# A change to a kernel

A Trainium2 kernel in raw Bass. Each change is traced through the code before it is run; then its result is given, and at the end why.

## The kernel

This version passes the check below. Parts that the changes do not touch are left out, as marked.

~~~python
import numpy as np
import concourse.bass as bass
from concourse import mybir
# ... lines 4 to 9 stand in the diff
P = 128
FEAT = 32
EMB = 10
HID = 16
MOUT = 8
HEADS = 4
EPS = 1e-5
TANH_GAIN = 1.593
PW_S = 0.17677669529663687
PW_V = 0.25
BIG = float(1 << 20)
FAR = 1.0e30
def build_gnn(nc, x, src, dst, attr10, attr3, weight, W1, W2, Wq, Wk, Wv, Wout, out):
    N = x.shape[0]
    E = src.shape[0]
    T = -(-E // P)
    T = -(-T // 28) * 28
    TAIL = E - (P - 1) * T
    assert 0 < TAIL <= T and T % 28 == 0
    GA = 7
    NGA = T // GA
    ITA = NGA // 2
    GB = 4
# ... lines 33 to 41 stand in the diff
    DREM = N - P * RPP
    assert 0 < DLAST < DR and DREM <= P and NGA % 2 == 0
    agg = nc.dram_tensor("agg_rows", [N, FEAT], F32, kind="Internal").ap()
    ctx = ExitStack()
    with ctx:
        def sb(name, shape, dt=F32):
            return ctx.enter_context(nc.sbuf_tensor(name, shape, dt))
        def pb(name, cols=512):
            return ctx.enter_context(nc.psum_tensor(name, [P, cols], F32))
        def sem(name):
            return ctx.enter_context(nc.semaphore(name))
        idx = sb("idx", [P, 2, T + 28], I32)
# ... lines 54 to 58 left out
        dstf = sb("dstf", [P, T])
        same = sb("same", [P, T + 1])
# ... lines 61 to 64 left out
        msg = sb("msg", [P, T, FEAT])
        run = sb("run", [P, T + 1, FEAT])
        back = sb("back", [P, T, FEAT])
        x1d = xsd[:, :, 1, :]
        h1d = msg
# ... lines 70 to 81 stand in the diff
        taken_a = {0: 0, 1: 0}
        def in_a(layer, *dims):
            n, at = int(np.prod(dims)), taken_a[layer]
            taken_a[layer] += n
            assert taken_a[layer] <= 4 * HEADS * T
            v = area_a[:, at:at + n]
            names = "abc"[:len(dims)]
            return v.rearrange(f"p ({' '.join(names)}) -> p {' '.join(names)}", **dict(zip(names, dims))) \
                if len(dims) > 1 else v
        emb = in_a(0, T, EMB)
        unit = in_a(0, T, 3)
        wn = in_a(0, T)
        score = in_a(1, HEADS, T)
# ... lines 95 to 101 stand in the diff
            n, at = int(np.prod(dims)), taken_b[layer]
            taken_b[layer] += n
            assert taken_b[layer] <= AREA, taken_b
            v = area_b[0:parts, at:at + n]
            names = "abcd"[:len(dims)]
            return v.rearrange(f"p ({' '.join(names)}) -> p {' '.join(names)}", **dict(zip(names, dims))) \
                if len(dims) > 1 else v
        raw = in_b(0, 2, GA, 2, FEAT)
# ... lines 110 to 124 stand in the diff
        q1s = in_b(1, NSB, GB, FEAT)
        h1s = in_b(1, NSB, GB, FEAT)
        hprod = in_b(1, GB, HEADS, FEAT)
        h1d_blk = in_b(1, P)
        h1dT = in_b(1, P)
        ytmp = in_b(1, GB, FEAT)
        yfirst = in_b(1, GB, FEAT)
        first_far = in_b(1, T)
        last_far = in_b(1, T)
# ... lines 134 to 137 left out
        idx_ring = sb("idx_ring", [P, 2, 2, GA], I32)
# ... lines 139 to 141 left out
        row_ring = sb("row_ring", [P, 2, GA, FEAT])
        NST = 2 * GA + DR
        stat = sb("stat", [P, 4, NST])
# ... lines 145 to 153 left out
        ends = sb("ends", [P, 2, FEAT])
        endT = sb("endT", [FEAT, 2, P])
# ... lines 156 to 163 stand in the diff
        wtop = T * FEAT
        wqk = msg_flat[:, wtop - 96:wtop].rearrange("p (a f) -> p a f", a=3)
# ... lines 166 to 169 left out
        turnA = pb("turnA")
        turnB = pb("turnB")
        tens = [pb("tens0", 1024), pb("tens1", 1024)]
        spare = pb("spare")
        s_pad = sem("pads_set")
        s_edges = sem("edges_loaded")
# ... lines 176 to 182 stand in the diff
        s_gsb = sem("folded_weights_on_sbuf")
        s_gbd = sem("block_weights_loaded")
        s_flags = sem("partition_flags_ready")
        s_id0 = sem("identity_zeroed")
# ... lines 187 to 193 stand in the diff
        s_cross = sem("crossing_flags_ready")
        s_crossT = sem("crossing_flags_turned")
        s_istg = sem("indices_staged")
# ... lines 197 to 199 left out
        s_rawa = sem("raw_read_by_scalar")
        s_cen = sem("centred")
# ... lines 202 to 208 stand in the diff
        s_hps = sem("hidden_product_ready")
        s_hid = sem("hidden_ready")
        s_turn = sem("channels_turned")
        s_turned = sem("turned_channels_on_sbuf")
        s_tens = sem("tensor_product_ready")
        s_tfree = sem("tensor_product_read")
        s_outs = sem("outputs_summed")
        s_tanh = sem("gates_ready")
        s_run = sem("running_sums_ready")
# ... lines 218 to 261 left out
        s_hold = {e: sem(f"held_{e}") for e in ("act", "dve", "pe", "pool", "sp")}
        def hold(eng, name, *waits):
            for s, v in waits:
                eng.wait_ge(s, v)
            eng.sem_inc(s_hold[name], 1)
        def full(ap, dims):
            return ap.to_broadcast(dims)
# ... lines 269 to 276 left out
            eng.dma_start(dest[P - 1:P, 0:TAIL * w], v).then_inc(s, 16)
            return 48
# ... lines 279 to 285 stand in the diff
            edge_loads(sp, dst_i[:, :], dst, s_edges)
            edge_loads(sp, idx[:, 0, :], src, s_edges)
            border = dst[0:(P - 1) * T].rearrange("(p n) -> p n", n=T)[:, T - 1:T]
            sp.dma_start(edge_i[1:P, 0:1], border, allow_slow_non_contiguous=True).then_inc(s_edges, 16)
            border = dst[T:(P - 1) * T].rearrange("(p n) -> p n", n=T)[:, 0:1]
            sp.dma_start(edge_i[0:P - 2, 1:2], border, allow_slow_non_contiguous=True).then_inc(s_edges, 16)
            sp.dma_start(edge_i[P - 2:P - 1, 1:2],
                         dst[(P - 1) * T:(P - 1) * T + 1].rearrange("(p n) -> p n", n=1)).then_inc(s_edges, 16)
            edge_loads(sp, unit[:, :, :].rearrange("p t c -> p (t c)"), attr3, s_feat)
            edge_loads(sp, wn, weight, s_feat)
            edge_loads(sp, emb[:, :, :].rearrange("p t c -> p (t c)"), attr10, s_feat)
# ... lines 297 to 301 left out
                return ap[:, bass.ds(g * (DR * FEAT), n * FEAT)]
            def slot(b, n):
# ... lines 304 to 309 stand in the diff
            sp.dma_start(agg[ZC * P * ZR:ZC * P * ZR + P * ZREST, :].rearrange("(p a) f -> p (a f)", p=P),
                         zeros[:, 0:ZREST * FEAT]).then_inc(s_zfill, 16)
            sp.dma_start(agg[N - ZREM:N, :], zeros[0:ZREM, 0:FEAT]).then_inc(s_zfill, 16)
            def store(g, b, n):
                hold(sp, "sp", (s_ddone, g + 1))
                sp.dma_start(chunk(orows, g, n), slot(b, n)).then_inc(s_dst, 16)
            with sp.Fori(0, ITA - 2) as i:
                for b in range(2):
                    g = i * 2 + b
                    store(g, b, DR)
                    hold(sp, "sp", (s_dst, (g + 1) * 16))
                    sp.dma_start(slot(b, DR), chunk(xrows, g + 2, DR)).then_inc(s_xl[b], 16)
            store(NGA - 4, 0, DR)
            sp.wait_ge(s_dst, (NGA - 3) * 16)
            sp.dma_start(slot(0, DR), chunk(xrows, NGA - 2, DR)).then_inc(s_xl[0], 16)
            store(NGA - 3, 1, DR)
            sp.wait_ge(s_dst, (NGA - 2) * 16)
            sp.dma_start(slot(1, DLAST), chunk(xrows, NGA - 1, DLAST)).then_inc(s_xl[1], 16)
            sp.dma_start(xin[0:DREM, 1, DLAST, :], x[P * RPP:N, :]).then_inc(s_xl[1], 16)
            store(NGA - 2, 0, DR)
            store(NGA - 1, 1, DLAST)
            sp.dma_start(out[P * RPP:N, :], xin[0:DREM, 1, DLAST, :]).then_inc(s_dst, 16)
            sp.wait_ge(s_dst, (NGA + 1) * 16)
        @block.gpsimd
        def _(pool):
            nc.gpsimd.memset(ident[:], 0.0).then_inc(s_id0, 1)
# ... lines 336 to 341 stand in the diff
                    for side in range(2):
                        nc.gpsimd.indirect_dma_start(
                            raw[:, b, t, side, :], None, x,
                            bass.IndirectOffsetOnAxis(ap=idx_ring[:, b, side, t:t + 1], axis=0)
                        ).then_inc(s_gath[b], 16)
            def scatters(g, b):
                hold(pool, "pool", (s_rows, g + 1))
                for t in range(GA):
                    nc.gpsimd.indirect_dma_start(
                        agg, bass.IndirectOffsetOnAxis(ap=sidx_ring[:, b, t:t + 1], axis=0),
                        row_ring[:, b, t, :], None, bounds_check=N - 1, oob_is_err=False
                    ).then_inc(s_scat, 16)
            def scattered(g):
                pool.wait_ge(s_scat, (g + 1) * (16 * GA))
                pool.sem_inc(s_rfree, 1)
            pool.sem_inc(s_rfree, 2)
# ... lines 358 to 383 left out
            pool.wait_ge(s_dst, (NGA + 1) * 16)
            pool.sem_inc(s_ofree, NSB)
            def out_scatters(i, first):
                for s in range(NSB):
                    k = i * NSB + s
                    if not first:
                        pool.wait_ge(s_osc[s], i * (16 * GB))
                        pool.sem_inc(s_ofree, 1)
                    hold(pool, "pool", (s_orow, k + 1), (s_sstg, k + 1))
                    for t in range(GB):
                        nc.gpsimd.indirect_dma_start(
                            out, bass.IndirectOffsetOnAxis(ap=sidx_ring_b[:, s, t:t + 1], axis=0),
                            out_ring[:, s, t, :], None, bounds_check=N - 1, oob_is_err=False
# ... lines 397 to 401 left out
            nc.gpsimd.indirect_dma_start(out, bass.IndirectOffsetOnAxis(ap=fixidx[:, 0:1], axis=0),
                                         fixrow[:], None, bounds_check=N - 1, oob_is_err=False
                                         ).then_inc(s_last, 16)
            for s in range(NSB):
                pool.wait_ge(s_osc[s], ITB * 16 * GB)
# ... lines 407 to 432 stand in the diff
            assert len(loads) == N_LOADS
            def stage_indices(g, b):
# ... lines 435 to 444 stand in the diff
            nc.scalar.copy(wqkvT, turnA[0:FEAT, 0:3 * P].rearrange("p (a e) -> p a e", a=3)).then_inc(s_wTs, 1)
            act.wait_ge(s_gps, 1)
            nc.scalar.activation(gu[:, 0, :], turnB[0:FEAT, 0:P], ACT.Copy, scale=float(FEAT) ** -0.5)
            nc.scalar.activation(gu[:, 1, :], turnB[0:FEAT, P:2 * P], ACT.Copy,
                                 scale=1.0 / HEADS).then_inc(s_gsb, 1)
# ... lines 450 to 453 left out
            def cols(ap, start, n, axis_len=None):
                return ap[:, start:start + n] if isinstance(start, int) else ap[:, bass.ds(start, n)]
# ... lines 456 to 461 stand in the diff
            def squares(n, gathered, dense):
                act.wait_ge(s_cen, n)
                if gathered:
                    nc.scalar.activation(pos, cen.rearrange("p (t s) f -> p t s f", s=2), ACT.Relu)
                    last = nc.scalar.activation(sqr, cen, ACT.Square)
                if dense:
                    last = nc.scalar.activation(dsqr[:], dcen[:], ACT.Square)
                last.then_inc(s_sq, 1)
            def deviation(n):
                act.wait_ge(s_var, n)
                nc.scalar.activation(stat[:, 2, :], stat[:, 1, :], ACT.Sqrt, bias=eps[:, 0:1],
                                     scale=1.0 / FEAT).then_inc(s_std, 1)
            def hidden(g, b):
                act.wait_ge(s_embT, g + 1)
                nc.scalar.copy(embT, small[0:GA * EMB, 0:P]).then_inc(s_embS, 1)
# ... lines 477 to 497 stand in the diff
                if not last:
                    take_rows(g + 1, 1 - b, i + 1 + b)
# ... lines 500 to 505 stand in the diff
            with act.Fori(0, ITA - 1) as i:
                for b in range(2):
# ... lines 508 to 511 left out
            nc.scalar.activation(back[:], msg[:], ACT.Square).then_inc(s_dq, 1)
            act.wait_ge(s_dv, 1)
            nc.scalar.activation(seg_f[:, 2, :], seg_f[:, 1, :], ACT.Sqrt, bias=eps[:, 0:1],
                                 scale=1.0 / FEAT).then_inc(s_dd, 1)
            def stage_src(k, s):
                return nc.scalar.copy(idx_ring_b[:, s, :],
                                      idx[:, 0, k * GB:(k + 1) * GB] if isinstance(k, int)
                                      else idx[:, 0, bass.ds(k * GB, GB)]).then_inc(s_istgb, 1)
            for s in range(NSB):
                stage_src(s, s)
            def sources(i, s, turn):
                k = i * NSB + s
                hold(act, "act", (s_gb[s], turn * (16 * GB)))
# ... lines 525 to 527 left out
            def stage_dst(k):
                return nc.scalar.copy(h1d_blk.rearrange("p (t f) -> p t f", f=FEAT),
                                      cols(h1d, k * GB, GB)).then_inc(s_hdB, 1)
# ... lines 531 to 533 left out
            def layer1(i, s, last):
                k = i * NSB + s
                act.wait_ge(s_hdT, k + 1)
                nc.scalar.copy(h1dT, turnA[:, 0:P]).then_inc(s_hdS, 1)
# ... lines 538 to 544 left out
                nc.scalar.activation(stat_b[:, s, 2, :], stat_b[:, s, 1, :], ACT.Sqrt, bias=eps[:, 0:1],
                                     scale=1.0 / FEAT).then_inc(s_bd, 1)
                hold(act, "act", (s_hsT, k + 1))
                nc.scalar.copy(h1sT[:, k, :] if isinstance(k, int) else h1sT[:, bass.ds(k, 1), :],
                               turnB[:, 0:P] if isinstance(k, int) else turnB[:, None, 0:P]).then_inc(s_hsS, 1)
# ... lines 550 to 556 left out
            with act.Fori(0, ITB) as i:
                for s in range(NSB):
                    k = i * NSB + s
                    hold(act, "act", (s_vused, k + 1))
                    nc.scalar.copy(h1sT_ring[:, s:s + 1].rearrange("p s t f -> p s (t f)"),
                                   h1sT[:, bass.ds(k, 1), :]).then_inc(s_hvB, 1)
                    hold(act, "act", (s_ofree, k + 1))
# ... lines 564 to 570 stand in the diff
            mm.then_inc(s_wT, 1)
            pe.wait_ge(s_wTs, 1)
            for h in range(HEADS):
                w = slice(h * FEAT, (h + 1) * FEAT)
                nc.tensor.matmul(turnB[0:FEAT, w], wqkvT[:, 0, w], wqkvT[:, 1, w], start=True, stop=True)
                mm = nc.tensor.matmul(turnB[0:FEAT, P + h * FEAT:P + (h + 1) * FEAT], wqkvT[:, 2, w], wout,
                                      start=True, stop=True)
            mm.then_inc(s_gps, 1)
            pe.wait_ge(s_cross, 1)
            for a in range(3):
                mm = nc.tensor.transpose(small[0:FEAT, a * P:(a + 1) * P], crossing[:, a, :], ident[:])
            mm.then_inc(s_crossT, 1)
# ... lines 583 to 589 stand in the diff
                pe.wait_ge(s_embB, g + 1)
                nc.tensor.transpose(small[0:GA * EMB, 0:P], emb_blk[:, b], ident[:]).then_inc(s_embT, 1)
                pe.wait_ge(s_embS, g + 1)
# ... lines 593 to 615 stand in the diff
                for b in range(2):
                    products(i * 2 + b, b)
                    prepare(i * 2 + b + 1, 1 - b)
            products(NGA - 2, 0)
            prepare(NGA - 1, 1)
            products(NGA - 1, 1)
            def cross(n, done):
                pe.wait_ge(s_ends, done + 1)
                nc.tensor.transpose(small[0:n, 0:P], ends[:, 0, 0:n], ident[:])
                nc.tensor.transpose(small[0:n, P:2 * P], ends[:, 1, 0:n], ident[:]).then_inc(s_endT, 1)
                pe.wait_ge(s_carT, done + 1)
                nc.tensor.transpose(small[:, 2 * P:2 * P + n], carryT[0:n, 0, :], ident[0:n, 0:n])
                nc.tensor.transpose(small[:, 2 * P + FEAT:2 * P + FEAT + n], carryT[0:n, 1, :],
                                    ident[0:n, 0:n]).then_inc(s_car, 1)
# ... lines 630 to 633 left out
            with pe.Fori(0, ITB) as i:
                for s in range(NSB):
# ... lines 636 to 638 left out
                    nc.tensor.transpose(turnA[:, 0:P], h1d_blk, ident[:]).then_inc(s_hdT, 1)
# ... lines 640 to 643 left out
                    nc.tensor.transpose(turnB[:, 0:P], h1s[:, s].rearrange("p t f -> p (t f)"),
                                        ident[:]).then_inc(s_hsT, 1)
# ... lines 646 to 657 left out
        def _(dve):
            v = nc.vector
            def cols(ap, start, n):
                return ap[:, start:start + n] if isinstance(start, int) else ap[:, bass.ds(start, n)]
            def spread(ap, axis, dims):
                full = [slice(None)] * (len(ap.shape) + 1)
                full[axis] = None
                return ap[tuple(full)].to_broadcast(dims)
            q = slice(96, P)
            v.memset(idx[:], 0)
            v.memset(edge_i[:], -1)
            v.memset(dst_i[q, TAIL:T], int(BIG))
            v.memset(unit[q, TAIL:T, :], 1.0)
            v.memset(wn[q, TAIL:T], 0.0)
# ... lines 672 to 679 stand in the diff
            v.memset(eps[:], EPS)
            v.memset(same[:], 0.0)
# ... lines 682 to 695 stand in the diff
            v.tensor_tensor(crossing[:, 0, 0:1], edge_f[:, 0:1], dstf[:, 0:1], ALU.is_equal)
            v.tensor_tensor(crossing[:, 1, 0:1], dstf[:, T - 1:T], edge_f[:, 1:2], ALU.is_equal)
            v.drain()
            v.tensor_copy(crossing[:, 2, :], first_run[:, T - 1:T].to_broadcast([P, FEAT]))
            v.tensor_copy(crossing[:, 0, 1:FEAT], crossing[:, 0, 0:1].to_broadcast([P, FEAT - 1]))
            v.tensor_copy(crossing[:, 1, 1:FEAT], crossing[:, 1, 0:1].to_broadcast([P, FEAT - 1])).then_inc(s_cross, 1)
            goes_on = same_far
            v.tensor_copy(goes_on[:, 0:T - 1], same[:, 1:T])
# ... lines 704 to 709 left out
            v.scalar_tensor_tensor(sidx[:], goes_on[:, 0:T], BIG, dstf[:], ALU.mult, ALU.add)
            v.scalar_tensor_tensor(fixidx[:], fixrow[:, 0:1], BIG, dstf[:, 0:1], ALU.mult, ALU.add)
            dve.wait_ge(s_feat, 16 * 9)
            v3 = msg_flat[:, 0:3 * T].rearrange("p (t c) -> p t c", c=3)
            v.tensor_tensor(v3, unit, unit, ALU.mult)
            v.tensor_scalar(wn, wn, TANH_GAIN, None, ALU.mult)
            v.drain()
            v.tensor_reduce(dstf[:], v3, AX, ALU.add).then_inc(s_vsq, 1)
# ... lines 718 to 728 left out
            v.reciprocal(dstf[:], same_far[:, 0:T])
# ... lines 730 to 742 stand in the diff
            def centre(b_next, turn, g, b, dense_wait):
                if b_next is not None:
                    hold(dve, "dve", (s_gath[b_next], turn * (16 * 2 * GA)))
                    rows = raw[:, b_next].rearrange("p t s f -> p (t s) f")
                    v.tensor_reduce(stat[:, 0, 0:NG2], rows, AX, ALU.add)
                if g is not None:
                    hold(dve, "dve", (s_xl[b], dense_wait))
                    v.tensor_reduce(stat[:, 0, NG2:NST], xin[:, b], AX, ALU.add)
                v.drain()
                v.tensor_scalar(stat[:, 3, :], stat[:, 0, :], 1.0 / FEAT, None, ALU.mult)
                v.drain()
                if b_next is not None:
                    last = v.tensor_tensor(cen, rows, spread(stat[:, 3, 0:NG2], 2, [P, NG2, FEAT]), ALU.subtract)
                    last.then_inc(s_rawd, 1)
                if g is not None:
                    last = v.tensor_tensor(dcen[:], xin[:, b], spread(stat[:, 3, NG2:NST], 2, [P, DR, FEAT]),
                                           ALU.subtract)
                v.drain().then_inc(s_cen, 1)
            def variance(n, gathered, dense):
                dve.wait_ge(s_sq, n)
                if gathered:
                    last = v.tensor_reduce(stat[:, 1, 0:NG2], sqr, AX, ALU.add)
                if dense:
# ... lines 766 to 793 stand in the diff
                v.drain()
                v.tensor_tensor(vmix, vmix, outs[:, :, 3 * MOUT:].rearrange("p t (k w) -> p t w k", k=3), ALU.add)
# ... lines 796 to 811 stand in the diff
                v.drain()
            def layer0(i, b, last):
                g = i * 2 + b
                wait = (i + 1) * 16
                if last:
# ... lines 817 to 841 stand in the diff
            layer0(ITA - 1, 0, False)
            layer0(ITA - 1, 1, True)
            v.drain()
            for f in range(FEAT):
                v.tensor_tensor_scan(back[:, ::-1, f], same[:, T:0:-1], msg[:, ::-1, f], 0.0, ALU.mult, ALU.add)
            def cross(n, done, far):
# ... lines 848 to 874 left out
            v.tensor_tensor(fixrow[:], back[:, 0, :], carry[:, 0, :], ALU.add).then_inc(s_fix, 1)
# ... lines 876 to 893 left out
            v.tensor_tensor(msg[:], x1d, spread(s3, 2, [P, T, FEAT]), ALU.subtract).then_inc(s_dc, 1)
            dve.wait_ge(s_dq, 1)
            v.tensor_reduce(s1, back[:], AX, ALU.add).then_inc(s_dv, 1)
# ... lines 897 to 903 left out
            dve.sem_inc(s_agread, NSB)
            dve.sem_inc(s_qfree, 1)
            def source_rows(i, s, turn):
# ... lines 907 to 916 left out
                v.tensor_tensor(c1s[:, s], x1s[:, s], spread(stat_b[:, s, 3, :], 2, [P, GB, FEAT]),
                                ALU.subtract).then_inc(s_bc, 1)
            source_rows(0, 0, 1)
            def scores(i, s, last):
# ... lines 921 to 927 left out
                v.tensor_reduce(stat_b[:, s, 1, :], q1s[:, s], AX, ALU.add).then_inc(s_bv, 1)
# ... lines 929 to 935 left out
                v.tensor_tensor(hprod, tens[s % 2][:, 0:GB * P].rearrange("p (t h f) -> p t h f", t=GB, h=HEADS),
                                spread(h1s[:, s], 2, [P, GB, HEADS, FEAT]), ALU.mult).then_inc(s_qfree, 1)
# ... lines 938 to 964 left out
            v.tensor_tensor(seg_b, score, seg_m, ALU.subtract).then_inc(s_sm, 1)
# ... lines 966 to 989 left out
            dve.sem_inc(s_vfree, 1)
            dve.sem_inc(s_vused, NSB)
            with dve.Fori(0, ITB) as i:
                for s in range(NSB):
                    k = i * NSB + s
                    hold(dve, "dve", (s_v, k + 1))
                    v.tensor_tensor(hprod, tens[s % 2][:, 0:GB * P].rearrange("p (t h f) -> p t h f", t=GB, h=HEADS),
                                    score[:, :, bass.ds(k * GB, GB)].rearrange("p h t -> p t h")[:, :, :, None]
                                    .to_broadcast([P, GB, HEADS, FEAT]), ALU.mult).then_inc(s_vfree, 1)
# ... lines 999 to 1036 left out
~~~

## The check

Each version is built for the chip and then run in the instruction-level simulator with its race detector on. The run must end, and the outputs must be finite and agree with the reference within bounds. A version can fail by a data race, a semaphore race, a deadlock, NaN or inf, wrong values, a read of memory that it has not written, or a refusal by the build. The simulator fills memory that was never written with NaN and refuses most reads of bytes that still belong to an earlier tile.

## Change 1, to the kernel above

~~~diff
--- before.py
+++ after.py
@@ -4,6 +4,7 @@
 from contextlib import ExitStack
 F32 = mybir.dt.float32
 I32 = mybir.dt.int32
+BF16 = mybir.dt.bfloat16
 ALU = mybir.AluOpType
 ACT = mybir.ActivationFunctionType
 AX = mybir.AxisListType.X
@@ -33,9 +34,10 @@
     NSB = 7
     NGB = T // GB
     ITB = NGB // NSB
-    CH = 2 * FEAT + 2 * MOUT
-    OUTS = 6 * MOUT
-    HALF = HID // 2 * OUTS
+    SC = 4 * MOUT
+    VU = 2 * MOUT
+    OG = 3 * MOUT
+    OUTS = 2 * OG
     RPP = N // P
     DR = -(-RPP // NGA)
     DLAST = RPP - (NGA - 1) * DR
@@ -70,12 +72,14 @@
         base = run
         h1sT = back[:, :, :].rearrange("p t f -> p (t f)").rearrange("p (k e) -> p k e", e=P)
         prod = back[:, :, :].rearrange("p t f -> p (t f)")[:, 0:GA * HID * OUTS].rearrange(
-            "p (t j o) -> p t j o", t=GA, o=OUTS)
+            "p (b j o) -> p b j o", b=2 * GA, o=OG)
         ident = sb("ident", [P, P])
         eps = sb("eps", [P, 1])
         wscale = sb("wscale", [P, 1])
         w1bd = sb("w1bd", [GA * EMB, GA * HID])
-        w2r = sb("w2r", [CH, HID, OUTS])
+        w_s = sb("w2_scalar_stack", [4 * SC, 2, HID, OG], BF16)
+        w_v = sb("w2_vector_stack", [6 * VU, HID, MOUT], BF16)
+        identb = sb("identb", [P, P], BF16)
         gbd = sb("gbd", [P, GB, P])
         ubd = sb("ubd", [P, GB, P])
         area_a = sb("features_or_scores", [P, 4 * HEADS * T])
@@ -95,7 +99,7 @@
         seg_f = in_a(1, HEADS, T)
         seg_b = in_a(1, HEADS, T)
         seg_m = in_a(1, HEADS, T)
-        AREA = 5920
+        AREA = 7832
         area_b = sb("working_buffers", [P, AREA])
         taken_b = {0: 0, 1: 0}
         def in_b(layer, *dims, parts=P):
@@ -110,15 +114,26 @@
         cen = in_b(0, GA * 2, FEAT)
         sqr = in_b(0, GA * 2, FEAT)
         pos = in_b(0, GA, 2, FEAT)
-        chan = in_b(0, GA, CH)
-        vprod = in_b(0, GA, 2 * MOUT, 3)
+        val_s = in_b(0, GA, SC)
+        val_v = in_b(0, GA, 3, VU)
+        stack_s = in_b(0, GA * 4 * SC // 2).bitcast(BF16).rearrange("p (t a c) -> p t a c", t=GA, a=4)
+        stack_v = in_b(0, GA * 3 * 6 * VU // 2).bitcast(BF16).rearrange("p (t a c) -> p t a c", t=GA * 3, a=6)
+        rest_s = sqr.rearrange("p n f -> p (n f)")[:, 0:GA * SC].rearrange("p (t c) -> p t c", c=SC)
+        rest_v = cen.rearrange("p n f -> p (n f)")[:, 0:GA * 3 * VU].rearrange("p (t c) -> p t c", c=VU)
+        vprod = pos.rearrange("p t s f -> p (t s f)")[:, 0:GA * 3 * VU].rearrange(
+            "p (t u k) -> p t u k", t=GA, k=3)
         emb_blk = in_b(0, 2, GA * EMB)
         embT = in_b(0, P, parts=GA * EMB)
         hid = in_b(0, 2, GA, HID)
-        chanT = in_b(0, GA, P, parts=CH)
-        outs = in_b(0, GA, OUTS)
-        gate = in_b(0, 2, GA, 2 * MOUT)
-        vmix = in_b(0, GA, MOUT, 3)
+        stackT_s = in_b(0, GA * P // 2).bitcast(BF16).rearrange("c (t e) -> c t e", t=GA)
+        stackT_v = in_b(0, GA * 3 * P // 2, parts=6 * VU).bitcast(BF16).rearrange("c (t k e) -> c t k e", t=GA, k=3)
+        msgT = in_b(0, FEAT, GA + 1)
+        runT = in_b(0, 2, FEAT, GA + 1)
+        sameT = in_b(0, 2, FEAT, GA + 1)
+        behind = back[:, :, :].rearrange("p t f -> p (t f)")[:, GA * HID * OUTS:]
+        outs = behind[:, 0:GA * OUTS].rearrange("p (t o) -> p t o", t=GA)
+        gate = behind[:, 336:336 + 4 * GA * MOUT].rearrange("p (a t o) -> p a t o", a=2, t=GA)
+        vmix = behind[:, 560:560 + 3 * GA * MOUT].rearrange("p (t w k) -> p t w k", t=GA, w=MOUT)
         agg_ring = in_b(1, NSB, GB, FEAT)
         x1s = in_b(1, NSB, GB, FEAT)
         c1s = in_b(1, NSB, GB, FEAT)
@@ -156,8 +171,19 @@
         carryT = sb("carryT", [FEAT, 2, P])
         carry = sb("carry", [P, 2, FEAT])
         back_flat = back[:, :, :].rearrange("p t f -> p (t f)")
-        w2a = back_flat[0:CH, 0:HID * OUTS].rearrange("p (j o) -> p j o", o=OUTS)
-        w2b = back_flat[0:CH, HID * OUTS:HID * OUTS * 3 // 2].rearrange("p (j o) -> p j o", o=OUTS // 2)
+        def in_back(at, parts, *dims):
+            n = int(np.prod(dims))
+            names = "abc"[:len(dims)]
+            return back_flat[0:parts, at:at + n].rearrange(f"p ({' '.join(names)}) -> p {' '.join(names)}",
+                                                           **dict(zip(names, dims)))
+        w2s = in_back(0, SC, HID, OG)
+        w2d = in_back(384, VU, HID, MOUT)
+        w2e = in_back(512, VU, HID, MOUT)
+        w2v = in_back(640, VU, HID, MOUT)
+        w2s_rest = in_back(768, SC, HID, OG)
+        w2v_rest = in_back(1152, VU, HID, MOUT)
+        w2s_part = back_flat[0:SC, 1280:1280 + 576].bitcast(BF16).rearrange("p (a j o) -> p a j o", a=3, o=OG)
+        w2v_part = back_flat[0:VU, 1856:1856 + 192].bitcast(BF16).rearrange("p (a j o) -> p a j o", a=3, o=MOUT)
         msg_flat = msg[:, :, :].rearrange("p t f -> p (t f)")
         ZR = 28
         zeros = xsd[:, T - ZR // 2:T, :, :].rearrange("p t s f -> p (t s f)")
@@ -176,7 +202,8 @@
         s_feat = sem("edge_features_loaded")
         s_wz = sem("weight_buffers_zeroed")
         s_wl = sem("weights_loaded")
-        s_w2 = sem("w2_built")
+        s_w2p = sem("w2_parts_ready")
+        s_w2 = sem("w2_stacks_loaded")
         s_wT = sem("attention_weights_turned")
         s_wTs = sem("turned_weights_on_sbuf")
         s_gps = sem("folded_weights_ready")
@@ -187,7 +214,6 @@
         s_id = sem("identity_ready")
         s_zset = sem("zeros_set")
         s_zfill = sem("agg_rows_zeroed")
-        s_idx = sem("indices_ready")
         s_const = sem("act_constants_ready")
         s_vsq = sem("vector_norms_summed")
         s_vstd = sem("vector_norms_ready")
@@ -202,7 +228,13 @@
         s_sq = sem("squared")
         s_var = sem("variance_summed")
         s_std = sem("deviation_ready")
-        s_chan = sem("channels_ready")
+        s_val = sem("channels_ready")
+        s_part1 = sem("first_parts_ready")
+        s_rest1 = sem("first_rests_ready")
+        s_part2 = sem("second_parts_ready")
+        s_chan = sem("stacks_ready")
+        s_same = sem("segment_flags_spread")
+        s_mfree = sem("messages_kept")
         s_embB = sem("emb_block_staged")
         s_embT = sem("emb_turned")
         s_embS = sem("emb_on_sbuf")
@@ -279,7 +311,7 @@
         ZC = N // (P * ZR)
         ZREST = (N - ZC * P * ZR) // P
         ZREM = N - ZC * P * ZR - P * ZREST
-        N_LOADS = GA + 2 * (3 + 2 * 3) + 3 + 3 + 1
+        N_LOADS = 2 * 3 + 2 + GA + 3 + 1
         @block.sync
         def _(sp):
             sp.wait_ge(s_pad, 1)
@@ -304,6 +336,12 @@
                 return xin[:, b, 0:n, :].rearrange("p r f -> p (r f)")
             for b in range(2):
                 sp.dma_start(slot(b, DR), chunk(xrows, b, DR)).then_inc(s_xl[b], 16)
+            sp.wait_ge(s_w2p, 1)
+            for turn, parts in enumerate(((0, 0, 0, 1), (2, 1, 1))):
+                for place, part in enumerate(parts):
+                    sp.dma_start(w_s[place * SC:(place + 1) * SC, turn, :, :], w2s_part[:, part]).then_inc(s_w2, 16)
+            for place, part in enumerate((0, 0, 1, 1, 2, 0)):
+                sp.dma_start(w_v[place * VU:(place + 1) * VU, :, :], w2v_part[:, part]).then_inc(s_w2, 16)
             sp.wait_ge(s_zset, 1)
             sp.dma_start(agg[0:ZC * P * ZR, :].rearrange("(c p a) f -> p c (a f)", c=ZC, p=P),
                          zeros[:, None, :].to_broadcast([P, ZC, ZR * FEAT])).then_inc(s_zfill, 16)
@@ -336,6 +374,8 @@
             pool.wait_ge(s_id0, 1)
             nc.gpsimd.affine_select(out=ident[:], in_=ident[:], compare_op=ALU.not_equal, fill=1.0, base=0,
                                     pattern=[[-1, P]], channel_multiplier=1).then_inc(s_id, 1)
+            pool.wait_ge(s_id, 1)
+            nc.gpsimd.tensor_copy(identb[:], ident[:]).then_inc(s_id, 1)
             def gathers(g, b):
                 hold(pool, "pool", (s_istg, g + 1), (s_rawd, g + 1), (s_rawa, g + 1))
                 for t in range(GA):
@@ -407,26 +447,22 @@
             pool.wait_ge(s_last, 16)
         @block.scalar
         def _(act):
+            act.sem_inc(s_rawa, 2)
+            act.sem_inc(s_mfree, 1)
             act.wait_ge(s_wz, 1)
             loads = []
             def load(dest, source):
                 act.dma_start(dest, source).then_inc(s_wl, 16)
                 loads.append(1)
+            w2_rows = W2.rearrange("j (i u w) -> i u j w", i=7, w=MOUT)
+            WA_S, WB_S, WA_G, WB_G, WC, WD, WE = range(7)
+            load(w2d, w2_rows[WD])
+            load(w2e, w2_rows[WE])
+            for rows, plan in ((slice(0, VU), (WA_S, WA_G, WC)), (slice(VU, SC), (WB_S, WB_G, WE))):
+                for col, which in enumerate(plan):
+                    load(w2s[rows, :, col * MOUT:(col + 1) * MOUT], w2_rows[which])
             for t in range(GA):
                 load(w1bd[t * EMB:(t + 1) * EMB, t * HID:(t + 1) * HID], W1)
-            w2v = W2.rearrange("j (i u w) -> i u j w", i=7, w=MOUT)
-            WA_S, WB_S, WA_G, WB_G, WC, WD, WE = range(7)
-            for side in range(2):
-                u = slice(side * MOUT, (side + 1) * MOUT)
-                at = side * FEAT
-                for col, which in ((0, WA_S), (1, WA_G), (2, WC)):
-                    load(w2a[at:at + MOUT, :, col * MOUT:(col + 1) * MOUT], w2v[which, u])
-                for k in range(3):
-                    rows = slice(at + MOUT + k, at + FEAT, 3)
-                    load(w2a[rows, :, (3 + k) * MOUT:(4 + k) * MOUT], w2v[WD, u])
-                    load(w2b[rows, :, k * MOUT:(k + 1) * MOUT], w2v[WE, u])
-            for col, which in ((0, WB_S), (1, WB_G), (2, WE)):
-                load(w2a[2 * FEAT:CH, :, col * MOUT:(col + 1) * MOUT], w2v[which])
             for a, w in enumerate((Wq, Wk, Wv)):
                 load(wqk[:, a, :], w.rearrange("h f o -> (h f) o"))
             load(wout, Wout)
@@ -435,10 +471,6 @@
                 return nc.scalar.copy(idx_ring[:, b, :, :],
                                       idx[:, :, g * GA:(g + 1) * GA] if isinstance(g, int)
                                       else idx[:, :, bass.ds(g * GA, GA)]).then_inc(s_istg, 1)
-            act.wait_ge(s_idx, 1)
-            stage_indices(0, 0)
-            stage_indices(1, 1)
-            act.sem_inc(s_rawa, 2)
             act.wait_ge(s_vsq, 1)
             nc.scalar.activation(same_far[:, 0:T], dstf[:, :], ACT.Sqrt).then_inc(s_vstd, 1)
             act.wait_ge(s_wT, 1)
@@ -456,6 +488,8 @@
             def take_rows(g, b, turn):
                 nc.scalar.copy(emb_blk[:, b].rearrange("p (t c) -> p t c", c=EMB),
                                cols(emb, g * GA, GA)).then_inc(s_embB, 1)
+                nc.scalar.copy(sameT[:, b, :, 1:], cols(same, g * GA, GA)[:, None, :].to_broadcast(
+                    [P, FEAT, GA])).then_inc(s_same, 1)
                 hold(act, "act", (s_gath[b], turn * (16 * 2 * GA)))
                 nc.scalar.copy(cols(xsd, g * GA, GA), raw[:, b]).then_inc(s_rawa, 1)
                 stage_indices(g + 2, b)
@@ -477,21 +511,36 @@
                 act.wait_ge(s_hps, g + 1)
                 nc.scalar.activation(hid[:, b].rearrange("p t j -> p (t j)"), small[:, P:P + GA * HID], ACT.Relu,
                                      scale=2.0 ** 0.5 / (4 * EMB ** 0.5)).then_inc(s_hid, 1)
-                act.wait_ge(s_turn, g * 2 + 1)
-                nc.scalar.copy(chanT[:, 0:4, :].rearrange("c t e -> c (t e)"), turnA[0:CH, :]).then_inc(s_turned, 1)
-                act.wait_ge(s_turn, g * 2 + 2)
-                nc.scalar.copy(chanT[:, 4:GA, :].rearrange("c t e -> c (t e)"),
-                               turnB[0:CH, 0:(GA - 4) * P]).then_inc(s_turned, 1)
+                for pair in range(4):
+                    n = 2 if pair < 3 else 1
+                    bank = (turnA, turnB)[pair % 2][:, :].bitcast(BF16).rearrange("c (t a e) -> c t a e", t=2, a=4)
+                    act.wait_ge(s_turn, g * 4 + pair + 1)
+                    nc.scalar.copy(stackT_s[:, 2 * pair:2 * pair + n, :], bank[:, 0:n, 0, :])
+                    nc.scalar.copy(stackT_v[:, 2 * pair:2 * pair + n], bank[0:6 * VU, 0:n, 1:4, :]).then_inc(s_turned, 1)
+            def split(n):
+                act.wait_ge(s_val, n)
+                nc.scalar.copy(stack_s[:, :, 0:4:3, :], val_s[:, :, None, :].to_broadcast([P, GA, 2, SC]))
+                nc.scalar.copy(stack_v[:, :, 0:6:2, :],
+                               val_v.rearrange("p t k u -> p (t k) u")[:, :, None, :].to_broadcast(
+                                   [P, GA * 3, 3, VU])).then_inc(s_part1, 1)
+                act.wait_ge(s_rest1, n)
+                nc.scalar.copy(stack_s[:, :, 1, :], rest_s)
+                nc.scalar.copy(stack_v[:, :, 1:4:2, :],
+                               rest_v[:, :, None, :].to_broadcast([P, GA * 3, 2, VU])).then_inc(s_part2, 1)
             def gates(g):
                 act.wait_ge(s_outs, g + 1)
                 nc.scalar.activation(gate[:, 0], outs[:, :, 0:2 * MOUT], ACT.Tanh).then_inc(s_tanh, 1)
             def stage_rows(g, b):
                 hold(act, "act", (s_run, g + 1), (s_rfree, g + 1))
-                nc.scalar.copy(row_ring[:, b], cols(run, g * GA + 1, GA))
+                sums = runT[:, b, :, 1:].rearrange("p f t -> p t f")
+                nc.scalar.copy(cols(msg, g * GA, GA), msgT[:, :, 1:].rearrange("p f t -> p t f"))
+                nc.scalar.copy(cols(run, g * GA + 1, GA), sums).then_inc(s_mfree, 1)
+                nc.scalar.copy(row_ring[:, b], sums)
                 nc.scalar.copy(sidx_ring[:, b], cols(sidx, g * GA, GA)).then_inc(s_rows, 1)
             take_rows(0, 0, 1)
             squares(1, True, False)
             deviation(1)
+            split(1)
             hidden(0, 0)
             def layer0(i, b, last):
                 g = i * 2 + b
@@ -500,6 +549,7 @@
                 squares(g + 2, not last, True)
                 deviation(g + 2)
                 if not last:
+                    split(g + 2)
                     hidden(g + 1, 1 - b)
                 gates(g)
                 stage_rows(g, b)
@@ -564,7 +614,7 @@
                     nc.scalar.copy(sidx_ring_b[:, s, :], sidx[:, bass.ds(k * GB, GB)]).then_inc(s_sstg, 1)
         @block.tensor
         def _(pe):
-            pe.wait_ge(s_id, 1)
+            pe.wait_ge(s_id, 2)
             pe.wait_ge(s_wl, 16 * N_LOADS)
             for a in range(3):
                 mm = nc.tensor.transpose(turnA[0:FEAT, a * P:(a + 1) * P], wqk[:, a, :], ident[:])
@@ -583,7 +633,7 @@
             pe.wait_ge(s_flags, 1)
             pe.wait_ge(s_gsb, 1)
             pe.wait_ge(s_feat, 16 * 9)
-            pe.wait_ge(s_w2, 1)
+            pe.wait_ge(s_w2, 16 * 13)
             def prepare(g, b):
                 if not (isinstance(g, int) and g == 0):
                     pe.wait_ge(s_hid, g)
@@ -593,23 +643,31 @@
                 nc.tensor.matmul(small[:, P:P + GA * HID], embT, w1bd[:], start=True, stop=True).then_inc(s_hps, 1)
                 pe.wait_ge(s_chan, g + 1)
                 for t in range(GA):
-                    bank = turnA if t < 4 else turnB
-                    mm = nc.tensor.transpose(bank[0:CH, (t % 4) * P:(t % 4 + 1) * P], chan[:, t, :], ident[:])
-                    if t in (3, GA - 1):
+                    pair = t // 2
+                    bank = (turnA, turnB)[pair % 2][:, :].bitcast(BF16).rearrange("c (t a e) -> c t a e", t=2, a=4)
+                    if t in (4, 6):
+                        pe.wait_ge(s_turned, g * 4 + pair - 1)
+                    nc.tensor.transpose(bank[:, t % 2, 0, :], stack_s[:, t].rearrange("p a c -> p (a c)"), identb[:])
+                    for k in range(3):
+                        mm = nc.tensor.transpose(bank[0:6 * VU, t % 2, 1 + k, :],
+                                                 stack_v[:, 3 * t + k].rearrange("p a c -> p (a c)"), identb[:])
+                    if t % 2 or t == GA - 1:
                         mm.then_inc(s_turn, 1)
             def products(g, b):
                 for t in range(GA):
                     n = g * GA + t
-                    if t == 0:
-                        pe.wait_ge(s_turned, g * 2 + 1)
-                    if t == 4:
-                        pe.wait_ge(s_turned, g * 2 + 2)
+                    if t % 2 == 0:
+                        pe.wait_ge(s_turned, g * 4 + (t // 2 + 1))
                     pe.wait_ge(s_tfree, n + 1)
                     bank = tens[(b + t) % 2]
-                    for half in range(2):
-                        mm = nc.tensor.matmul(bank[:, half * 512:half * 512 + HALF], chanT[:, t, :],
-                                              w2r[:, half * (HID // 2):(half + 1) * (HID // 2), :].rearrange(
-                                                  "c j o -> c (j o)"), start=True, stop=True)
+                    for turn in range(2):
+                        nc.tensor.matmul(bank[:, 0:HID * OG], stackT_s[:, t, :],
+                                         w_s[:, turn].rearrange("c j o -> c (j o)"), start=(turn == 0),
+                                         stop=(turn == 1))
+                    vec = bank[:, 512:512 + HID * OG].rearrange("p (j o) -> p j o", o=OG)
+                    for k in range(3):
+                        mm = nc.tensor.matmul(vec[:, :, k * MOUT:(k + 1) * MOUT], stackT_v[:, t, k, :], w_v[:],
+                                              start=True, stop=True)
                     mm.then_inc(s_tens, 1)
             prepare(0, 0)
             with pe.Fori(0, ITA - 1) as i:
@@ -672,8 +730,7 @@
             v.memset(emb[q, TAIL:T, :], 0.0).then_inc(s_pad, 1)
             v.memset(zeros, 0.0).then_inc(s_zset, 1)
             v.memset(w1bd[:], 0.0)
-            v.memset(w2a, 0.0)
-            v.memset(w2b, 0.0)
+            v.memset(w_s[3 * SC:4 * SC, 1], 0.0)
             v.memset(gbd[:], 0.0)
             v.memset(ubd[:], 0.0).then_inc(s_wz, 1)
             v.memset(run[:, 0, :], 0.0)
@@ -682,14 +739,20 @@
             v.memset(stat[:], 1.0)
             v.memset(keepT[:], 0.0)
             v.memset(endT[:], 0.0)
-            v.memset(wscale[:], PW_V)
-            v.drain()
-            v.memset(wscale[2 * FEAT:CH], 1.5 ** 0.5 * PW_V)
+            v.memset(runT, 0.0)
+            v.memset(sameT, 0.0)
+            v.memset(wscale[0:SC], 1.5 ** 0.5 * PW_V)
+            v.drain()
+            v.memset(wscale[0:VU], PW_V)
             dve.wait_ge(s_edges, 16 * 9)
             v.tensor_copy(dstf[:], dst_i[:])
             v.tensor_copy(edge_f[:], edge_i[:])
             v.drain()
-            v.tensor_scalar(idx[:, 1, 0:T], dstf[:], float(N - 1), None, ALU.min).then_inc(s_idx, 1)
+            v.tensor_scalar(idx[:, 1, 0:T], dstf[:], float(N - 1), None, ALU.min)
+            v.drain()
+            for b in range(2):
+                v.tensor_copy(idx_ring[:, b], idx[:, :, b * GA:(b + 1) * GA])
+            v.drain().then_inc(s_istg, 2)
             v.tensor_tensor(same[:, 1:T], dstf[:, 1:T], dstf[:, 0:T - 1], ALU.is_equal)
             v.tensor_scalar(first_run[:], dstf[:], dstf[:, 0:1], None, ALU.is_equal)
             v.tensor_scalar(last_run[:], dstf[:], dstf[:, T - 1:T], None, ALU.is_equal)
@@ -730,13 +793,21 @@
             v.drain()
             v.tensor_tensor(unit, unit, spread(dstf[:], 2, [P, T, 3]), ALU.mult)
             dve.wait_ge(s_wl, 16 * N_LOADS)
-            v.tensor_scalar(w2r[:, :, 0:2 * MOUT], w2a[:, :, 0:2 * MOUT], PW_S, None, ALU.mult)
-            v.tensor_scalar(w2r[:, :, 2 * MOUT:3 * MOUT], w2a[:, :, 2 * MOUT:3 * MOUT], wscale[0:CH, 0:1], None,
-                            ALU.mult)
-            v.tensor_scalar(w2a[:, :, 3 * MOUT:], w2a[:, :, 3 * MOUT:], PW_V * 3.0 ** -0.5, None, ALU.mult)
-            v.drain()
-            v.scalar_tensor_tensor(w2r[:, :, 3 * MOUT:], w2b, -PW_V * 6.0 ** -0.5, w2a[:, :, 3 * MOUT:],
-                                   ALU.mult, ALU.add).then_inc(s_w2, 1)
+            v.tensor_scalar(w2s[:, :, 0:2 * MOUT], w2s[:, :, 0:2 * MOUT], PW_S, None, ALU.mult)
+            v.tensor_scalar(w2s[:, :, 2 * MOUT:], w2s[:, :, 2 * MOUT:], wscale[0:SC, 0:1], None, ALU.mult)
+            v.tensor_scalar(w2d, w2d, PW_V * 3.0 ** -0.5, None, ALU.mult)
+            v.drain()
+            v.scalar_tensor_tensor(w2v, w2e, -PW_V * 6.0 ** -0.5, w2d, ALU.mult, ALU.add)
+            v.drain()
+            for part in range(3):
+                for whole, rest, parts in ((w2s, w2s_rest, w2s_part), (w2v, w2v_rest, w2v_part)):
+                    v.tensor_copy(parts[:, part], whole if part == 0 else rest)
+                v.drain()
+                for whole, rest, parts in ((w2s, w2s_rest, w2s_part), (w2v, w2v_rest, w2v_part)):
+                    if part < 2:
+                        v.tensor_tensor(rest, whole if part == 0 else rest, parts[:, part], ALU.subtract)
+                v.drain()
+            v.drain().then_inc(s_w2p, 1)
             dve.sem_inc(s_tfree, 2)
             dve.sem_inc(s_rawd, 2)
             NG2 = 2 * GA
@@ -766,28 +837,39 @@
                     last = v.tensor_reduce(stat[:, 1, NG2:NST], dsqr[:], AX, ALU.add)
                 v.drain().then_inc(s_var, 1)
             def channels(g):
-                v.tensor_tensor(chan[:, :, 0:2 * FEAT].rearrange("p t (s f) -> p t s f", s=2), pos,
-                                stat[:, 3, 0:NG2].rearrange("p (t s) -> p t s", s=2)[:, :, :, None].to_broadcast(
-                                    [P, GA, 2, FEAT]), ALU.mult)
-                v.drain()
+                scale = stat[:, 3, 0:NG2].rearrange("p (t s) -> p t s", s=2)
+                v.tensor_tensor(val_s[:, :, 0:VU].rearrange("p t (s u) -> p t s u", s=2), pos[:, :, :, 0:MOUT],
+                                spread(scale, 3, [P, GA, 2, MOUT]), ALU.mult)
                 for side in range(2):
-                    v.tensor_tensor(
-                        vprod[:, :, side * MOUT:(side + 1) * MOUT, :],
-                        chan[:, :, side * FEAT + MOUT:(side + 1) * FEAT].rearrange("p t (u k) -> p t u k", k=3),
-                        spread(cols(unit, g * GA, GA), 2, [P, GA, MOUT, 3]), ALU.mult)
-                v.drain()
-                v.tensor_reduce(chan[:, :, 2 * FEAT:CH], vprod, AX, ALU.add).then_inc(s_chan, 1)
+                    v.tensor_tensor(val_v[:, :, :, side * MOUT:(side + 1) * MOUT].rearrange("p t k u -> p t u k"),
+                                    pos[:, :, side, MOUT:].rearrange("p t (u k) -> p t u k", k=3),
+                                    scale[:, :, side:side + 1][:, :, :, None].to_broadcast([P, GA, MOUT, 3]), ALU.mult)
+                v.drain()
+                v.tensor_tensor(vprod, val_v.rearrange("p t k u -> p t u k"),
+                                spread(cols(unit, g * GA, GA), 2, [P, GA, VU, 3]), ALU.mult)
+                v.drain()
+                v.tensor_reduce(val_s[:, :, VU:], vprod, AX, ALU.add).then_inc(s_val, 1)
+            def first_rest(n):
+                dve.wait_ge(s_part1, n)
+                v.tensor_tensor(rest_s, val_s, stack_s[:, :, 0, :], ALU.subtract)
+                v.tensor_tensor(rest_v, val_v.rearrange("p t k u -> p (t k) u"), stack_v[:, :, 0, :],
+                                ALU.subtract).then_inc(s_rest1, 1)
+            def third_part(n):
+                dve.wait_ge(s_part2, n)
+                v.tensor_tensor(stack_s[:, :, 2, :], rest_s, stack_s[:, :, 1, :], ALU.subtract)
+                v.tensor_tensor(stack_v[:, :, 5, :], rest_v, stack_v[:, :, 1, :], ALU.subtract).then_inc(s_chan, 1)
             def multiply(g, b, t):
                 dve.wait_ge(s_tens, g * GA + (t + 1))
                 v.tensor_tensor(
-                    prod[:, t].rearrange("p (a j) o -> p a j o", a=2),
-                    tens[(b + t) % 2][:, :].rearrange("p (a c) -> p a c", a=2)[:, :, 0:HALF].rearrange(
-                        "p a (j o) -> p a j o", o=OUTS),
-                    hid[:, b, t, :].rearrange("p (a j) -> p a j", a=2)[:, :, :, None].to_broadcast(
-                        [P, 2, HID // 2, OUTS]), ALU.mult).then_inc(s_tfree, 1)
-            def messages(g):
-                v.drain()
-                v.tensor_reduce(outs, prod.rearrange("p t j o -> p t o j"), AX, ALU.add).then_inc(s_outs, 1)
+                    prod[:, 2 * t:2 * t + 2],
+                    tens[(b + t) % 2][:, :].rearrange("p (a c) -> p a c", a=2)[:, :, 0:HID * OG].rearrange(
+                        "p a (j o) -> p a j o", o=OG),
+                    hid[:, b, t, :][:, None, :, None].to_broadcast([P, 2, HID, OG]), ALU.mult).then_inc(s_tfree, 1)
+            def messages(g, b):
+                v.drain()
+                v.tensor_reduce(outs.rearrange("p t (a o) -> p (t a) o", a=2), prod.rearrange("p b j o -> p b o j"),
+                                AX, ALU.add).then_inc(s_outs, 1)
+                v.tensor_copy(msgT[:, :, 0:1], runT[:, 1 - b, :, GA:])
                 v.drain()
                 v.tensor_tensor(vmix, spread(outs[:, :, 2 * MOUT:3 * MOUT], 3, [P, GA, MOUT, 3]),
                                 spread(cols(unit, g * GA, GA), 2, [P, GA, MOUT, 3]), ALU.mult)
@@ -796,16 +878,14 @@
                 hold(dve, "dve", (s_tanh, g + 1))
                 v.tensor_tensor(gate[:, 1], gate[:, 0], spread(cols(wn, g * GA, GA), 2, [P, GA, 2 * MOUT]), ALU.mult)
                 v.drain()
-                m = cols(msg, g * GA, GA)
-                v.tensor_copy(m[:, :, 0:MOUT], gate[:, 1, :, 0:MOUT])
-                v.tensor_tensor(m[:, :, MOUT:].rearrange("p t (w k) -> p t w k", k=3), vmix,
+                hold(dve, "dve", (s_mfree, g + 1), (s_same, g + 1))
+                v.tensor_copy(msgT[:, 0:MOUT, 1:].rearrange("p f t -> p t f"), gate[:, 1, :, 0:MOUT])
+                v.tensor_tensor(msgT[:, MOUT:, 1:].rearrange("p (w k) t -> p t w k", k=3), vmix,
                                 spread(gate[:, 1, :, MOUT:], 3, [P, GA, MOUT, 3]), ALU.mult)
-                for t in range(GA):
-                    n = g * GA + t
-                    v.drain()
-                    last = v.scalar_tensor_tensor(cols(run, n + 1, 1), cols(run, n, 1), cols(same, n, 1),
-                                                  cols(msg, n, 1), ALU.mult, ALU.add)
-                last.then_inc(s_run, 1)
+                v.drain()
+                v.tensor_tensor_scan(runT[:, b].rearrange("p f t -> p (f t)"),
+                                     sameT[:, b].rearrange("p f t -> p (f t)"),
+                                     msgT.rearrange("p f t -> p (f t)"), 0.0, ALU.mult, ALU.add).then_inc(s_run, 1)
             def invert(n):
                 dve.wait_ge(s_std, n)
                 v.reciprocal(stat[:, 3, :], stat[:, 2, :])
@@ -817,25 +897,32 @@
                     wait = (i + 2) * 16
                 centre(None if last else 1 - b, i + 1 + b, g, b, wait)
                 dve.wait_ge(s_hid, g + 1)
-                for t in range(0, 4):
+                for t in range(0, 3):
                     multiply(g, b, t)
                 variance(g + 2, not last, True)
-                for t in range(4, 6):
+                for t in range(3, 5):
                     multiply(g, b, t)
                 invert(g + 2)
                 if not last:
                     channels(g + 1)
+                multiply(g, b, 5)
                 v.scalar_tensor_tensor(dcen[:], dcen[:], 0.0, spread(stat[:, 3, NG2:NST], 2, [P, DR, FEAT]),
                                        ALU.max, ALU.mult)
+                if not last:
+                    first_rest(g + 2)
                 multiply(g, b, 6)
                 v.drain()
                 v.tensor_tensor(xin[:, b], xin[:, b], dcen[:], ALU.add).then_inc(s_ddone, 1)
-                messages(g)
+                if not last:
+                    third_part(g + 2)
+                messages(g, b)
             centre(0, 1, None, None, None)
             dve.wait_ge(s_gbd, 16 * 2 * GB)
             variance(1, True, False)
             invert(1)
             channels(0)
+            first_rest(1)
+            third_part(1)
             with dve.Fori(0, ITA - 1) as i:
                 for b in range(2):
                     layer0(i, b, False)
~~~

### Trace

**1. Hunks in order.**
- Constants: BF16, SC=32, VU=16, OG=24, OUTS=48.
- `prod` becomes [14,16,24] per partition. New `w_s`, `w_v`, `identb` in bf16; `w2r` goes.
- AREA 5920→7832. `chan`/`chanT` give way to `val_*`, `stack_*`, `stackT_*`; new `msgT`, `runT`, `sameT`; `outs`, `gate`, `vmix` move into `back`; `vprod` and the rests alias `pos`, `sqr`, `cen`.
- W2 staging in `back` is laid out anew.
- Semaphores: `s_idx` goes; `s_w2p`, `s_val`, `s_part1`, `s_rest1`, `s_part2`, `s_same`, `s_mfree` come; `s_w2` counts DMAs.
- SP: 13 weight DMAs. Pool: `identb`. ACT: loads, `split`, pairwise turns, `stage_rows` now fills `msg` and `run`.
- PE: bf16 transposes, five matmuls per t. DVE: weight split, channels, scan, new layer-0 order.

**2. Space in `area_b`.** Layer 0: raw 896, cen/sqr/pos 1344, val 224+336, stacks 448+1008, emb_blk 140, embT 128, hid 224, stackT 448+1344, msgT 256, runT 512, sameT 512. The sum is 7820 ≤ 7832. `behind` needs 5376+728=6104 of T·32, so T ≥ 191. E is not printed; layer 1's printed 5504+2T inside the old 5920 bounds T by 208, so T is 168 or 196 at most. 168 needs E in 21337..21504, 196 needs 24893..25088; a size of 25000 gives 196 with TAIL 108. At 196, 6272 floats suffice. The SBUF total cannot be formed.

**3. Weights.** Do the part products cover the full one? Scalars: stack places hold a0,a1,a2,a0 (`0:4:3`). Turn 0 uses w0,w0,w0,w1 and turn 1 uses w2,w1,w1,0, the zero from `v.memset(w_s[3 * SC:4 * SC, 1], 0.0)`. Vectors: places a0,a1,a0,a1,a0,a2 against w0,w0,w1,w1,w2,w0. The dropped terms are tiny. `wscale` is 1.5^0.5·PW_V on 0:32, then PW_V on 0:16 after a drain, matching the rows `WC` and `WE`. Loads: 2+6+7+3+1=19=N_LOADS. DMAs: 4+3+6=13, and PE waits 16*13.
The staging at 0:2048 of `back` lies under `prod`; the first multiply waits `s_tens`, which follows `s_w2`, hence those reads are finished.

**4. Turn banks.** A bank holds 2·4·128 bf16 = 2 KiB. The outputs are unit step, even length and 4-byte aligned; the Trainium skill's PSUM page says a 2-byte transpose then lands each element at its own address. Input, identity and output are all bf16. Does PE overwrite a pair still being read? At t=4 it waits `s_turned` ≥ 4g+1 and at t=6 ≥ 4g+2, and the next group's t=0 and t=2 follow the products' waits for 4g+3 and 4g+4. ACT reads one bank while PE writes the other.

**5. Matmuls.** Turn 0 starts and turn 1 accumulates over 384 columns in the first bank. In the second bank each k uses `start=True`, clearing bits but not data, over disjoint strided columns that never accumulate again. `s_tens` is on the last matmul. Moving [96,16,8] and stationary [96,128] agree in K.

**6. Split handshake.** Group 0: `channels(0)` → s_val 1, `split(1)` → s_part1 1, `first_rest(1)` → s_rest1 1, ACT → s_part2 1, `third_part(1)` → s_chan 1, which `prepare(0)` awaits. In layer0(g) all use g+2, and `prepare(g+1)` waits g+2. Can `split(g+2)` overwrite stacks still being transposed? `hidden(g)` earlier on ACT waited s_turn 4g+4. `rest_s` in `sqr` and `rest_v` in `cen` are next written after `third_part` (by ACT only after the next `s_cen`), and their ACT readers precede `s_part2`. `vprod` over `pos` is separated from pos's reads by a drain.
Could the order block? DVE reaches multiply 6 with `products(g)` already released, and PE's `prepare(g+1)` needs `third_part(g+2)` only afterwards. ACT's `hidden(g+1)` waits on that PE work, not the reverse. No cycle appears.

**7. Indices.** DVE now fills both `idx_ring` slots, drains, and adds 2 to `s_istg`; pool waits 1 and 2. ACT's later staging follows its wait on `s_vsq`, which DVE raises after writing `idx`.

**8. Scan and carry.** `sameT[..., 0]` stays 0, so each f row restarts with the carry in `msgT[..., 0]`, copied from `runT[1-b]`; for g=0 that is the memset zero. The carry copy precedes the `s_mfree` hold: does it meet ACT's read of `msgT` for g-1? DVE's `variance(g+2)` waited `s_sq` from `squares(g+2)`, queued after `stage_rows(g-1)` on ACT, and it touches other elements anyway. `sameT[1-b]` is rewritten by `take_rows(g+1)` after ACT waited s_run g. ACT's late `row_ring` read uses runT[1-b] while the next scan writes runT[b].

**9. Who now writes `msg`, and who waits?** Earlier DVE wrote `m = cols(msg, ...)` itself. Now ACT does, in `stage_rows`: `nc.scalar.copy(cols(msg, g * GA, GA), msgT[:, :, 1:]...)`, then the `run` copy with `.then_inc(s_mfree, 1)`.
Counting: `act.sem_inc(s_mfree, 1)` gives 1, so after `stage_rows(g)` it is g+2. `messages(g)` holds for g+1, meaning groups up to g-1 are kept. With NGA=28: g=0 needs 1; g=14 needs 15 (group 13 kept); the last, g=27, needs 28 (group 26 kept). Group 27 is kept only when s_mfree reaches 29.

**10. The reader after the loop.** DVE runs `layer0(ITA - 1, 1, True)`, whose last instruction is the scan incrementing `s_run` to 28. Then come `v.drain()` and `v.tensor_tensor_scan(back[:, ::-1, f], same[:, T:0:-1], msg[:, ::-1, f], ...)`. The reversed scan begins at column 195, in group 27. ACT can start group 27's copy only at `(s_run, g + 1)` = 28, plus `s_rfree`. Does the drain cover it? It waits on DVE's own pipe only. Does another printed line wait for 29? `layer0` ends at `messages`, the lines after it are printed consecutively, and none waits on `s_mfree`, `s_rows` or any ACT signal. The page on the chip's layout states that the engines run in parallel and synchronise only through semaphores. So ACT's write of msg[:, 189:196] and DVE's read of it have no order.

**11. Same gap for `run`.** Its last columns are now ACT's too; the later readers lie in omitted lines and are left undecided.

**12. Weighing.** Space, shapes, counts and handshakes up to the loop's end hold on the printed lines. The unordered pair in step 10 exists on every schedule, and the DVE read is likely to come early, seeing stale values. The race detector should report it before any comparison of outputs. The forecast is a data race on `msg` between ACT's last `stage_rows` and DVE's backward scan.

Verdict before the run: it fails with a data race (chance of passing: 6 in 100).

### Result

The version failed with a data race.

~~~text
RaceCondition: Single-core race (core 0)
WRITE(msg) without proper synchronization with prior op READ(msg) which is DVE instruction #1021, but this WRITE is only synchronized with DVE instructions through #1020.
Prior Instruction I-2946 : DVE TensorScalarPtr out=[dt.float32@back_set+6240:[[6272, 128], [-32, 196]]] in=[dt.float32@same_set+196:[[197, 128], [-1, 196]], 0, dt.float32@msg_set+6240:[[6272, 128], [-32, 196]]] op0=AluOpType.mult reverse0=False op1=AluOpType.add reverse1=False apply_transpose=False is_tensor_scalar_addr=False is_scalar_tensor_tensor=True is_tensor_tensor_scan=True negate_second_output=False 
Current Instruction I-1351 : ACT TensorCopy out=[dt.float32@msg_set+6048:[[6272, 128], [1, 224]]] in=[dt.float32@working_buffers_set+6541:[[7832, 128], [1, 7], [8, 32]]] 
~~~

## Trying a fix

Step 10 found this: DVE #1021 reads `msg` from offset 6240 (column 195); ACT's write at 6048 (224 elements, columns 189 to 195) is ordered only after DVE #1020. DVE must wait for `s_mfree` at 29, which also closes step 11's gap on `run`.

~~~diff
--- before.py
+++ after.py
@@ -930,4 +930,5 @@
             layer0(ITA - 1, 1, True)
             v.drain()
+            dve.wait_ge(s_mfree, NGA + 1)
             for f in range(FEAT):
                 v.tensor_tensor_scan(back[:, ::-1, f], same[:, T:0:-1], msg[:, ::-1, f], 0.0, ALU.mult, ALU.add)
~~~

The initial 1 and 28 increments make 29, reached only by group 27's `run` copy, which follows its `msg` copy on ACT, so both arrays are complete before the scan. ACT needs only `s_run` and `s_rfree` there, so no cycle appears. The later `row_ring` copy reads `runT`, which begins at 6796, above layer 1's old bound of 5920. Left-out later lines and the untested output accuracy remain the risk. Chance of passing: 88 in 100.

The patched version passed the check.

The run confirms that the added wait closes the reported race and that no second fault shows in the simulator; the patched version was not run on a chip. The patch cures the fault. The backward scan reads only `msg` of the two arrays; with this wait it also follows ACT's last copy into `run`. Since the later readers of `run` are left out, the run does not show whether that array alone needed the wait.

## Why change 1 failed

Before the change DVE wrote `msg` itself, so the backward scan followed on the same queue behind `v.drain()`. With ACT as the writer, that drain orders only DVE's own work. A chip could be harmed too: by the architecture page of the Trainium skill engines run in parallel and synchronise only through semaphores, so the scan could take stale columns.

The trace in hindsight. The forecast was right, and steps 9 and 10 decided it. The 196 long scan in the message confirms T = 196; the size 25000 in step 2 was a guess and stays unconfirmed. The area sum recounts to 7820, and the message's source offset 6541 is 6540 + 1, the second element of `msgT`. Step 11 left `run` open because its later readers are left out; the semaphore of the repair's wait is raised by the `run` copy, so the wait covers any later DVE read of `run` too. One clause of step 6 is false: `prepare(g+1)` does wait on ACT's `hidden(g+1)`, through `s_embS` and, at t=4 and t=6, through `s_turned`. The two alternate, each wait being for work that the other can already do, so the conclusion that no cycle arises stands. The patched version's passing run also supports that conclusion and the weight step as far as the simulator goes; it proves nothing about the chip.

To carry over. When a buffer's writer moves to another engine, check each reader after the loop as well as those inside it: a hold that trails by one group leaves the last group's write unordered against such a reader unless another wait covers it, and a drain on the reader's engine does not cover it.
